# A change to a kernel

A Trainium2 kernel in raw Bass. Each change is traced through the code before it is run; then its result is given, and at the end why.

## The inputs

The reference program's inputs, by name, type and shape:

~~~text
x: float32 [64, 32, 128]
ctx_1024: float32 [64, 257, 128]
L0_xattn_Wv: float32 [128, 128]
L0_xattn_Wk: float32 [128, 128]
L0_xattn_Wq: float32 [128, 128]
L0_xattn_Wo: float32 [128, 128]
L0_xattn_bo: float32 [128]
L0_attn_W_dkv: float32 [128, 32]
L0_attn_W_uk: float32 [32, 512]
L0_attn_W_uv: float32 [32, 512]
L0_attn_W_dq: float32 [128, 64]
L0_attn_W_uq: float32 [64, 512]
L0_attn_W_qr: float32 [64, 256]
L0_attn_W_kr: float32 [128, 32]
L0_attn_W_out: float32 [512, 128]
L0_attn_idx_wq: float32 [128, 256]
L0_attn_idx_wk: float32 [128, 64]
L0_attn_idx_w: float32 [4]
L0_attn_raw_delta: float32 [16]
L0_ffn_w_router: float32 [8, 128]
L0_ffn_w_gate: float32 [8, 352, 128]
L0_ffn_w_up: float32 [8, 352, 128]
L0_ffn_w_down: float32 [8, 128, 352]
~~~

## The kernel

This version passes the check below. Parts that the changes do not touch are left out, as marked.

~~~python
import concourse.bass as bass
from concourse import mybir
from contextlib import ExitStack
import math
F32 = mybir.dt.float32
F32R = mybir.dt.float32r
ALU = mybir.AluOpType
ACT = mybir.ActivationFunctionType
AX = mybir.AxisListType
# ... lines 10 to 17 stand in the diff
NH, DH, DR = 8, 64, 32
CKV, CQ = 32, 64
E, I = 8, 352
TB = 4
U = E * I // 128
PARTS = 3
STARTS = [n for n in range(U) if n == 0 or 128 * n // I != (128 * n - 128) // I or (128 * n + 127) // I != (128 * n - 1) // I]
Q = len(STARTS)
def run_of(n):
    return max(q for q in range(Q) if STARTS[q] <= n)
# ... lines 28 to 31 left out
def bc(ap, shape):
    return ap.broadcast_to(shape)
def f(ap):
# ... lines 35 to 41 stand in the diff
        def sb(name, shape, dt=F32, stack=held):
            return stack.enter_context(nc.sbuf_tensor(name, shape, dt))
        def sem(name):
            return held.enter_context(nc.semaphore(name))
        X = sb("X", [128, T, D])
        I128 = sb("I128", [128, 128])
# ... lines 48 to 55 left out
        WA = sb("WA", [CQ, NH, 2, 32])
        Wvo = sb("Wvo", [128, 2, D])
        cosT = sb("cosT", [128, 16])
        sinT = sb("sinT", [128, 16])
# ... lines 60 to 66 stand in the diff
        GH, GL = sb("GH", [128, U, 128], F32R), sb("GL", [128, U, 128], F32R)
        UH, UL = sb("UH", [128, U, 128], F32R), sb("UL", [128, U, 128], F32R)
        WH, WL = sb("WH", [128, U, D], F32R), sb("WL", [128, U, D], F32R)
# ... lines 70 to 84 stand in the diff
        OT = sb("OT", [128, 128], F32, first)
        WqS, WkS, WvS, WoS = (sb(n, [128, 128], F32, first) for n in ("WqS", "WkS", "WvS", "WoS"))
        boB = sb("boB", [128, D], F32, first)
        HM = sb("HM", [128, G], F32, first)
        small = sb("small", [128, 6, 16], F32, first)
        cpos, spos = sb("cpos", [128, 16], F32, first), sb("spos", [128, 16], F32, first)
# ... lines 91 to 97 stand in the diff
        xl = sb("xl", [128, 2, 128], F32, second)
        xlT = sb("xlT", [128, 2, 128], F32, second)
        cqT = sb("cqT", [CQ, 2, 128], F32, second)
        RR = sb("RR", [128, 2, 9, 32], F32, second)
        AB = sb("AB", [128, 2, 9, 32], F32, second)
        EX = sb("EX", [128, 2, 9, 32], F32, second)
        LG = sb("LG", [128, 2, 9, 32], F32, second)
        SPL = sb("SPL", [128, 2, 9, 2, 16], F32, second)
        MC = sb("MC", [128, 2, 9, 2, 16], F32, second)
        MS = sb("MS", [128, 2, 9, 2, 16], F32, second)
        TT = sb("TT", [128, 2, 10, 2, 32], F32, second)
        XT = sb("XT", [128, 2, 5, 128], F32, second)
        SS = sb("SS", [128, 2, 8, 32], F32, second)
        SD = sb("SD", [128, 2, 8, 32], F32, second)
        SE = sb("SE", [128, 2, 8, 32], F32, second)
        SN = sb("SN", [128, 2, 8, 32], F32, second)
        PTb = sb("PTb", [128, 2, 8, 32], F32, second)
        CKB = sb("CKB", [128, 2, 4, 32], F32, second)
        nm8 = sb("nm8", [128, 2, 8], F32, second)
# ... lines 117 to 131 stand in the diff
        hH, hL = sb("hH", [128, 6, 512], F32R), sb("hL", [128, 6, 512], F32R)
        YS = sb("YS", [128, 512])
        PS = held.enter_context(nc.psum_tensor("PS", [128, 8, 512], F32))
        bank = [PS[:, i, :] for i in range(8)]
        in_x = [sem(f"in_x{n}") for n in range(4)]
        in_ident, in_sa, in_wqk, in_attn, in_moe, in_rot = (sem("in_" + n) for n in ("ident", "sa", "wqk", "attn", "moe", "rot"))
        in_ctx = [sem(f"in_ctx{j}") for j in range(4)]
        ln_step, std_ready, ln_out = sem("ln_step"), sem("std_ready"), sem("ln_out")
        x1_stats, x2_stats = sem("x1_stats"), sem("x2_stats")
        ln_turned, ln_copied = sem("ln_turned"), sem("ln_copied")
        q_ready, q_scaled = sem("q_ready"), sem("q_scaled")
        pad_set = sem("pad_set")
        x_biased = sem("x_biased")
        rot_step, rot_act = sem("rot_step"), sem("rot_act")
        absorbed, absorbed_out = sem("absorbed"), sem("absorbed_out")
        in_sel = sem("in_sel")
# ... lines 148 to 153 stand in the diff
            sem("o_summed"), sem("wo_done"), sem("x1_ready"))
        b = {n: sem("b_" + n) for n in (
            "xl", "turned", "xlT", "cqT", "kv", "q", "rr", "abs", "exp", "ln", "copied", "sp", "mc", "ms",
            "rot", "dup", "T", "xt_a", "xt_v", "s", "ss", "max", "sub", "se", "sum", "inv", "norm", "pt", "pv",
            "os", "o", "x2", "pe_ready", "kr", "ckv", "blocks")}
        c = {n: sem("c_" + n) for n in (
            "xe", "turned", "xeT", "xeH", "xeL", "logits", "tk", "pair", "comb", "combT", "ct", "cbm", "cb",
# ... lines 161 to 168 stand in the diff
            return 2 * i + s - 1
        LN_STEPS = 8
        def finish_norm(v, n):
            done = [LN_STEPS * n]
            def step(ins):
                ins.then_inc(ln_step, 1)
                done[0] += 1
                return done[0]
            half, dif, dev = lnt[:, 0, :], lnt[:, 1, :], lnt[:, 2, :]
# ... lines 178 to 194 left out
        def _(sp):
            sp.dma_start(small[:, 0, :], bc(raw_delta.unsqueeze(0), [128, 16])).then_inc(in_rot, 16)
            for dst, src in ((cpos, cos_pos), (spos, sin_pos), (BM, own_sequence)):
                sp.dma_start(dst[:, :], src).then_inc(in_rot, 16)
# ... lines 199 to 211 stand in the diff
                sp.dma_start(dst, src).then_inc(in_attn, 16)
# ... lines 213 to 218 stand in the diff
            sp.dma_start(UW[:, :, :], w_up).then_inc(in_moe, 16)
            sp.dma_start(DW[:, :, :], w_down).then_inc(in_moe, 16)
            sp.dma_start(wrT[:, :], w_router).then_inc(in_moe, 16)
            sp.dma_start(rank[:, :], expert_rank).then_inc(in_moe, 16)
            with sp.Fori(2, T) as i:
                for j in range(4):
                    load_ctx(4 * i + j, j)
            sp.wait_ge(x1_stats, 2 * T)
            sp.dma_start(SEL[:, :, :], expert_sel).then_inc(in_sel, 16)
            sp.sem_inc(out_free, 1)
            with sp.Fori(0, TB) as tb:
                sp.wait_ge(c["out"], 4 * tb + 4)
                sp.dma_start(out[bass.ds(tb * 512, 512), :].rearrange("(t p) d -> p t d", p=128), OUT[:, :, :]).then_inc(stored, 16)
                sp.wait_ge(stored, 16 * tb + 16)
# ... lines 233 to 252 stand in the diff
                if counts(k):
                    g.wait_ge(o_summed, k)
                g.tensor_tensor(O2[:, :, :], OM[:, 0:2, :], OM[:, 2:4, :], ALU.add).then_inc(o_halved, 1)
                g.wait_ge(o_halved, k + 1)
                if j == 0 and counts(unit):
# ... lines 258 to 268 stand in the diff
            for j in range(4):
                mask_queries(j, j)
            g.wait_ge(ln_out, T)
            for n in range(4):
# ... lines 273 to 278 stand in the diff
                for j in range(4):
                    step(4 * i + j, j, i)
            for k in range(B - 4, B):
                step(k, k % 4, T - 1, True)
            sum_heads(B - 1, 3, T - 1)
            g.wait_ge(in_sel, 16)
            g.tensor_copy(SELr[:, :, :], SEL[:, :, :]).then_inc(sel_ready, 1)
            def first_stage(i):
                for s in range(2):
# ... lines 288 to 291 left out
                    g.tensor_tensor(CKB[:, s, :, :], bc(TT[:, s, 8, 0, :].unsqueeze(1), [128, 4, 32]),
                                    bc(BM[:, :].unsqueeze(2), [128, 4, 32]), ALU.mult).then_inc(b["blocks"], 1)
                for s in range(2):
                    w = first_of(i, s)
                    g.wait_ge(b["sp"], w)
                    full = [128, 9, 2, 16]
                    g.tensor_tensor(MS[:, s, :, :, :], SPL[:, s, :, :, :], bc(sinT[:, :].unsqueeze(1).unsqueeze(1), full), ALU.mult).then_inc(b["ms"], 1)
# ... lines 299 to 314 left out
            def weighted(tb, n):
                q = run_of(n)
                at = U * tb + n
                g.wait_ge(c["cb"], Q * tb + q + 1)
                g.wait_ge(c["hu"], at + 1)
                if counts(at - 1):
# ... lines 321 to 327 stand in the diff
                for n in range(U):
                    weighted(tb, n)
        @block.scalar
        def _(a):
            a.wait_ge(in_rot, 64)
            a.activation(small[:, 1, :], small[:, 0, :], ACT.Exp, scale=-1.0).then_inc(rot_act, 1)
# ... lines 334 to 336 left out
            a.wait_ge(in_wqk, 96)
            root(a, 0)
            def normed_out(n):
                a.wait_ge(ln_turned, n + 1)
                a.activation(XLT[:, 512 * n:512 * n + 512], bank[n][:, :], ACT.Copy).then_inc(ln_copied, 1)
            def scale_queries(n):
# ... lines 343 to 385 stand in the diff
                for j in range(4):
                    step(4 * i + j, j)
            for k in range(B - 4, B):
                step(k, k % 4, True)
            root(a, 1)
            def normed_turned(i):
                for s in range(2):
                    a.wait_ge(b["turned"], first_of(i, s))
                    a.activation(xlT[:, s, :], bank[s][:, 0:128], ACT.Copy).then_inc(b["xlT"], 1)
            def softmax_exp(i):
                for s in range(2):
                    a.wait_ge(b["sub"], second_of(i, s))
                    a.activation(SE[:, s, :, :], SD[:, s, :, :], ACT.Exp, scale=(DH + DR) ** -0.5).then_inc(b["se"], 1)
            def softplus_exp(i):
                for s in range(2):
# ... lines 401 to 403 left out
                    a.activation(RR[:, s, 0:8, :], q[:, :, 1, :], ACT.Copy).then_inc(b["rr"], 1)
# ... lines 405 to 408 left out
                    a.activation(EX[:, s, :, :], AB[:, s, :, :], ACT.Exp, scale=-1.0).then_inc(b["exp"], 1)
            def softplus_log(i):
                for s in range(2):
                    w = first_of(i, s)
                    a.wait_ge(b["exp"], w)
                    a.activation(LG[:, s, :, :], EX[:, s, :, :], ACT.Ln, bias=1.0).then_inc(b["ln"], 1)
                for s in range(2):
                    q = bank[2 + s][:, :].rearrange("p (h c d) -> p h c d", c=2, d=32)
                    a.activation(TT[:, s, 0:8, 0, :], q[:, :, 0, :], ACT.Copy).then_inc(b["copied"], 1)
# ... lines 418 to 457 left out
            def spread(tb, q):
                a.wait_ge(c["cbm"], Q * tb + q + 1)
# ... lines 460 to 462 left out
                a.activation(CB[:, q % 2, :], bank[7][:, :], ACT.Copy).then_inc(c["cb"], 1)
            def hidden_high(tb, n):
# ... lines 465 to 469 left out
                a.activation(hH[:, slot(o), :], hc[:, o % 2, :], ACT.Copy).then_inc(c["hH"], 1)
            def summed(tb):
                a.wait_ge(c["down"], U * tb)
                a.activation(YS[:, :], bank[6][:, :], ACT.Copy).then_inc(c["ys"], 1)
            def block_of(tb, first=False):
                for n in range(U):
                    if n in STARTS and not (first and n == 0):
                        spread(tb, run_of(n))
                    gated(tb, n)
                    if n == 3 and not first:
                        summed(tb)
# ... lines 481 to 487 stand in the diff
                        hidden_high(tb, n)
            block_of(0, True)
            with a.Fori(1, TB) as tb:
# ... lines 491 to 495 left out
        def _(v):
# ... lines 497 to 499 left out
            v.tensor_scalar(sm(1), sm(1), 1.0, None, ALU.add).then_inc(rot_step, 1)
# ... lines 501 to 503 left out
            v.tensor_scalar(sm(2), sm(2), -math.pi, math.pi / 2, ALU.mult, ALU.add).then_inc(rot_step, 1)
            v.wait_ge(rot_step, 3)
            v.scalar_tensor_tensor(out=sm(4), in0=sm(2), scalar=-1.0, in1=sm(2), op0=ALU.mult, op1=ALU.max).then_inc(rot_step, 1)
            v.wait_ge(rot_step, 4)
            v.tensor_scalar(sm(4), sm(4), -1.0, math.pi / 2, ALU.mult, ALU.add).then_inc(rot_step, 1)
            v.wait_ge(rot_act, 3)
            v.scalar_tensor_tensor(out=sm(1), in0=sm(3), scalar=-2.0, in1=sm(5), op0=ALU.mult, op1=ALU.mult).then_inc(rot_step, 1)
            v.scalar_tensor_tensor(out=sm(2), in0=sm(3), scalar=2.0, in1=sm(3), op0=ALU.mult, op1=ALU.mult).then_inc(rot_step, 1)
# ... lines 512 to 514 left out
            v.tensor_tensor(cosT[:, :], cpos[:, :], sm(2), ALU.mult).then_inc(rot_step, 1)
            v.tensor_tensor(sm(0), spos[:, :], sm(1), ALU.mult).then_inc(rot_step, 1)
            v.tensor_tensor(sinT[:, :], spos[:, :], sm(2), ALU.mult).then_inc(rot_step, 1)
            v.tensor_tensor(sm(3), cpos[:, :], sm(1), ALU.mult).then_inc(rot_step, 1)
            v.wait_ge(rot_step, 12)
            v.tensor_tensor(cosT[:, :], cosT[:, :], sm(0), ALU.subtract).then_inc(rot_step, 1)
            v.tensor_tensor(sinT[:, :], sinT[:, :], sm(3), ALU.add).then_inc(rot_step, 1)
            for t in range(T):
                if t % 4 == 0:
                    v.wait_ge(in_x[t // 4], 16)
                v.bn_stats(ST[:, t, :], X[:, t, :]).then_inc(x1_stats, 1)
            v.wait_ge(x1_stats, T)
            finish_norm(v, 0)
            for t in range(T):
                v.tensor_scalar(XL[:, t, :], X[:, t, :], mean[:, t:t + 1], rstd[:, t:t + 1], ALU.subtract, ALU.mult).then_inc(ln_out, 1)
            def maxima(k):
                if counts(4 * k):
                    v.wait_ge(exped, 4 * k)
# ... lines 533 to 590 stand in the diff
            v.tensor_copy(Wvo[:, :, :].rearrange("p r n -> p (r n)"), bank[6][:, 0:256]).then_inc(absorbed_out, 1)
            v.wait_ge(x_biased, 4)
            for k in range(4):
                step(k, k, 0)
            with v.Fori(1, T - 1) as i:
                for j in range(4):
# ... lines 597 to 603 stand in the diff
            finish_norm(v, 1)
            def normed_tiles(i):
                for s in range(2):
                    t = 2 * i + s
                    v.tensor_scalar(xl[:, s, :], X[:, bass.ds(t, 1), :].rearrange("p t d -> p (t d)"),
                                    mean[:, bass.ds(t, 1)], rstd[:, bass.ds(t, 1)], ALU.subtract, ALU.mult).then_inc(b["xl"], 1)
            def centred_scores(i):
                for s in range(2):
# ... lines 612 to 616 left out
                    v.tensor_reduce(nm8[:, s, :], SS[:, s, :, :], AX.X, ALU.max).then_inc(b["max"], 1)
                    v.wait_ge(b["max"], w)
                    v.tensor_tensor(SD[:, s, :, :], SS[:, s, :, :], bc(nm8[:, s, :].unsqueeze(2), [128, 8, 32]), ALU.subtract).then_inc(b["sub"], 1)
# ... lines 620 to 623 left out
            def keys_and_values(i):
                for s in range(2):
                    v.tensor_copy(RR[:, s, 8, :], bank[s][:, 256 + CKV:256 + CKV + DR]).then_inc(b["kr"], 1)
                    v.tensor_copy(TT[:, s, 8:10, 0, :], bc(bank[s][:, 256:256 + CKV].unsqueeze(1), [128, 2, 32])).then_inc(b["ckv"], 1)
            def probabilities(i):
                for s in range(2):
                    w = second_of(i, s)
                    v.wait_ge(b["se"], w)
                    v.tensor_reduce(s8[:, s, :], SE[:, s, :, :], AX.X, ALU.add).then_inc(b["sum"], 1)
# ... lines 633 to 660 left out
            def residual2(i):
                for s in range(2):
                    v.wait_ge(b["o"], second_of(i, s))
                    xt = X[:, bass.ds(2 * i + s - 2, 1), :].rearrange("p t d -> p (t d)")
                    v.tensor_tensor(xt, bank[6 + s][:, 128:256], xt, ALU.add).then_inc(b["x2"], 1)
                for s in range(2):
                    v.wait_ge(b["x2"], second_of(i, s))
                    xt = X[:, bass.ds(2 * i + s - 2, 1), :].rearrange("p t d -> p (t d)")
# ... lines 669 to 701 left out
                v.tensor_scalar(xe[:, t, :], X[:, t, :], mean[:, t:t + 1], rstd[:, t:t + 1], ALU.subtract, ALU.mult).then_inc(c["xe"], 1)
# ... lines 703 to 754 left out
            def result(tb):
                v.wait_ge(c["yT"], tb)
                v.wait_ge(out_free, tb)
                for n in range(4):
                    v.tensor_tensor(OUT[:, n, :], bank[5][:, 128 * n:128 * n + 128],
                                    X[:, bass.ds(4 * (tb - 1) + n, 1), :].rearrange("p t d -> p (t d)"), ALU.add).then_inc(c["out"], 1)
# ... lines 761 to 774 left out
        def _(t):
            t.wait_ge(in_ident, 16)
            def turn_x(n):
                for m in range(4):
                    t.wait_ge(ln_out, 4 * n + m + 1)
                    ins = t.transpose(bank[n][:, 128 * m:128 * m + 128], XL[:, 4 * n + m, :], I128[:, :])
                ins.then_inc(ln_turned, 1)
# ... lines 782 to 789 stand in the diff
            project_queries(3)
            def absorb():
                t.wait_ge(in_attn, 16 * 6)
                for h in range(NH):
                    ins = t.matmul(bank[5][0:CQ, 32 * h:32 * h + 32], uqT[:, h, :], ukT[:, h, :], start=True, stop=True)
                ins.then_inc(absorbed, 1)
                t.wait_ge(v_copied, 2)
                for h in range(NH):
                    hp, r = h // 2, h % 2
                    ins = t.matmul(bank[6][32 * hp:32 * hp + 32, 128 * r:128 * r + 128], uvT[:, h, :], woutS[:, h, :], start=True, stop=True)
                ins.then_inc(absorbed, 1)
            def project_keys(k, j, unit):
                t.wait_ge(in_ctx[j % 4], 16 * (unit + j // 4) + 16)
                if counts(k):
# ... lines 804 to 817 stand in the diff
                t.wait_ge(k_copied, k + 1)
                if counts(4 * k):
# ... lines 820 to 875 stand in the diff
            t.wait_ge(q_scaled, 4)
            score(0, 0)
            project_keys(2, 2, 0)
# ... lines 879 to 883 left out
            with t.Fori(1, T - 1) as i:
                for j in range(4):
                    step(4 * i + j, j, i)
# ... lines 887 to 892 stand in the diff
            def turn_normed(i):
                for s in range(2):
                    t.wait_ge(b["xl"], first_of(i, s))
                    t.transpose(bank[s][:, 0:128], xl[:, s, :], I128[:, :]).then_inc(b["turned"], 1)
            def latent_scores(i):
                for s in range(2):
# ... lines 899 to 902 left out
                    for j in range(4):
                        for r in range(2):
                            rows, q = slice(64 * r, 64 * r + 64), slice(32 * j, 32 * j + 32)
                            ins = t.matmul(bank[4 + 2 * r + s][32 * j:32 * j + 32, 0:128],
                                           XT[rows, s, 4, q], XT[rows, s, 0:4, q], start=True, stop=True)
                    ins.then_inc(b["s"], 1)
# ... lines 909 to 918 left out
            def weigh_compressed(i):
                for s in range(2):
                    t.wait_ge(b["blocks"], second_of(i, s))
                    t.wait_ge(b["pt"], second_of(i, s))
                    for r in range(2):
                        probs = PTb[:, s, 4 * r:4 * r + 4, :].rearrange("p h q -> p (h q)")
                        ins = t.matmul(bank[4 + s][:, 256 + 128 * r:384 + 128 * r], probs,
                                       CKB[:, s, :, :].rearrange("p j d -> p (j d)"), start=True, stop=True)
                    ins.then_inc(b["pv"], 1)
            def latent_out(i):
                for s in range(2):
                    t.wait_ge(b["os"], second_of(i, s))
                    for r in range(2):
                        ins = t.matmul(bank[6 + s][:, 128:256], OS[:, s, r, :], Wvo[:, r, :], start=(r == 0), stop=(r == 1))
                    ins.then_inc(b["o"], 1)
            def turn_rotated(i):
                for s in range(2):
                    t.wait_ge(b["dup"], first_of(i, s))
                    t.wait_ge(b["copied"], first_of(i, s))
                    for n in range(5):
                        src = TT[:, s, 2 * n:2 * n + 2, :, :].rearrange("p h c d -> p (h c d)")
                        dst = bank[2 + s][:, 128 * n:128 * n + 128] if n < 4 else bank[4 + s][:, 128:256]
                        ins = t.transpose(dst, src, I128[:, :])
# ... lines 942 to 965 left out
            def route(n):
                t.wait_ge(c["xeT"], n + 1)
                for m in range(4 * n, 4 * n + 4):
                    ins = t.matmul(bank[4][:, E * m:E * m + E], xeT[:, 128 * m:128 * m + 128], wrT[:, :], start=True, stop=True)
                ins.then_inc(c["logits"], 1)
            for n in range(4):
                for m in range(4):
                    t.wait_ge(c["xe"], 4 * n + m + 1)
                    ins = t.transpose(bank[n][:, 128 * m:128 * m + 128], xe[:, 4 * n + m, :], I128[:, :])
# ... lines 975 to 982 left out
            def gate_and_up(tb, n):
                at = U * tb + n
                xh, xl_ = xeH[:, bass.ds(512 * tb, 512)], xeL[:, bass.ds(512 * tb, 512)]
                for name, wh, wl, bk in (("gate", GH, GL, n % 2), ("up", UH, UL, 2 + n % 2)):
                    if counts(at - 1):
                        t.wait_ge(c["silu"] if name == "gate" else c["hu"], at - 1)
                    for q, (w_, x_) in enumerate(((wh, xh), (wl, xh), (wh, xl_))):
                        ins = t.matmul(bank[bk][:, :], w_[:, n, :], x_, start=(q == 0), stop=(q == 2))
                    ins.then_inc(c[name], 1)
            def down(tb, n):
# ... lines 993 to 998 left out
                for q, (w_, h_) in enumerate(((WH, hH), (WL, hH), (WH, hL))):
                    ins = t.matmul(bank[6][:, :], w_[:, o, :], h_[:, slot(o), :], start=(o == 0 and q == 0),
                                   stop=(o == U - 1 and q == 2))
                ins.then_inc(c["down"], 1)
            def turn_back(tb):
                t.wait_ge(c["ys"], tb)
                t.wait_ge(out_free, tb)
                for n in range(4):
                    ins = t.transpose(bank[5][:, 128 * n:128 * n + 128], YS[:, 128 * n:128 * n + 128], I128[:, :])
                ins.then_inc(c["yT"], 1)
            def block_of(tb, first=False):
                for n in range(U):
# ... lines 1011 to 1013 left out
                    if first and n == 1:
                        t.wait_ge(c["comb"], 5)
                        t.wait_ge(c["zero"], 1)
                        turn_weights(0)
                        turn_weights(1)
                        t.wait_ge(c["ct"], 1)
                        spread(tb, 0)
                    if first and n == 2:
                        for m in (2, 3):
                            t.wait_ge(c["ct"], m - 1)
                            turn_weights(m)
                    if n >= 3 or not first:
                        down(tb, n)
                    if n == 6 and not first:
# ... lines 1028 to 1034 stand in the diff
            t.wait_ge(c["xeL"], 4)
            block_of(0, True)
            with t.Fori(1, TB) as tb:
                block_of(tb)
# ... lines 1039 to 1041 left out
def kernel(x, ctx_1024, L0_xattn_Wv, L0_xattn_Wk, L0_xattn_Wq, L0_xattn_Wo, L0_xattn_bo, L0_attn_W_dkv, L0_attn_W_uk,
           L0_attn_W_uv, L0_attn_W_dq, L0_attn_W_uq, L0_attn_W_qr, L0_attn_W_kr, L0_attn_W_out, L0_attn_idx_wq,
           L0_attn_idx_wk, L0_attn_idx_w, L0_attn_raw_delta, L0_ffn_w_router, L0_ffn_w_gate, L0_ffn_w_up, L0_ffn_w_down):
    import numpy as np
    import concourse.bacc as bacc
    from concourse.bass_utils import run_bass_kernel_spmd
# ... lines 1048 to 1060 stand in the diff
        "w_kv": np.concatenate([a(L0_attn_W_dkv), a(L0_attn_W_kr)], axis=1),
        "w_uqT": a(L0_attn_W_uq).reshape(CQ, NH, DH).transpose(2, 1, 0),
        "w_ukT": a(L0_attn_W_uk).reshape(CKV, NH, DH).transpose(2, 1, 0),
        "w_uvT": a(L0_attn_W_uv).reshape(CKV, NH, DH).transpose(2, 1, 0),
        "w_qr": a(L0_attn_W_qr).reshape(CQ, NH, DR),
        "w_out": a(L0_attn_W_out).reshape(NH, DH, D).transpose(1, 0, 2),
        "raw_delta": a(L0_attn_raw_delta),
        "w_router": a(L0_ffn_w_router).T,
        "w_gate": a(L0_ffn_w_gate).transpose(2, 0, 1).reshape(D, U, 128),
        "w_up": a(L0_ffn_w_up).transpose(2, 0, 1).reshape(D, U, 128),
        "w_down": a(L0_ffn_w_down).transpose(0, 2, 1).reshape(U, 128, D).transpose(1, 0, 2),
        "ident": np.eye(128, dtype=np.float32),
        "head_mask": ((p[:, None] // XD) % G == np.arange(G)[None, :]).astype(np.float32),
        "cos_pos": np.cos(angle).astype(np.float32),
        "sin_pos": np.sin(angle).astype(np.float32),
        "own_sequence": (p[:, None] // L == np.arange(4)[None, :]).astype(np.float32),
        "expert_rank": np.tile(E - np.arange(E, dtype=np.float32), (128, 1)),
        "expert_sel": chosen,
    }
    arrays = {n: np.ascontiguousarray(v) for n, v in arrays.items()}
# ... lines 1081 to 1086 stand in the diff
~~~

## The check

Each version is built for the chip and then run in the instruction-level simulator with its race detector on. The run must end, and the outputs must be finite and agree with the reference within bounds. A version can fail by a data race, a semaphore race, a deadlock, NaN or inf, wrong values, a read of memory that it has not written, or a refusal by the build. The simulator fills memory that was never written with NaN and refuses most reads of bytes that still belong to an earlier tile. The race detector takes semaphore waits and drains, with what follows from them, as order. Queue order serves between TensorE's matmuls and transposes, except in the row-tile case below; on another engine it does not order a compute instruction's write after an earlier compute instruction's read, whatever the distance. It also counts as data races, when nothing orders them, two engines on one PSUM bank and 32-partition quadrant, reads included; two matmuls from different row tiles of one tiling mode into one bank and quadrant; and two Pool instructions in which different Q7 cores both read or both write the same 16 partitions, the cores being counted from each operand's start partition. A wait on an engine's compute instruction covers its earlier compute instructions. Most reads of SBUF or PSUM bytes last written under another tensor's name are refused, padding included.

## Change 1, to the kernel above

~~~diff
--- before.py
+++ after.py
@@ -10,8 +10,7 @@
 B, L, D = 64, 32, 128
 S = 257
 SP = 258
-SQ = 260
-KC = SP // 3
+KC = 128
 XH, XD = 16, 8
 G = 4
 T = B * L // 128
@@ -35,7 +34,7 @@
     return ap.bitcast(F32)
 def counts(value):
     return not isinstance(value, int) or value > 0
-def build(nc, x, ctxT, wq, wk, wv, wo, bo, w_dq, w_kv, w_uqT, w_ukT, w_uvT, w_qr, w_out, raw_delta,
+def build(nc, x, ctxT, ctx_last, v_last, wq, wk, wv, wo, bo, w_dq, w_kv, w_uqT, w_ukT, w_uvT, w_qr, w_out, raw_delta,
           w_router, w_gate, w_up, w_down, ident, head_mask, cos_pos, sin_pos, own_sequence, expert_rank, expert_sel, out):
     held = ExitStack()
     with held:
@@ -60,7 +59,7 @@
         BM = sb("BM", [128, 4])
         wrT = sb("wrT", [128, E])
         rank = sb("rank", [128, E])
-        SELr = sb("SELr", [32, Q, 128], F32R)
+        SELr = sb("SELr", [128, Q, 128], F32R)
         GW = sb("GW", [128, U, 128])
         UW = sb("UW", [128, U, 128])
         DW = sb("DW", [128, U, D])
@@ -70,15 +69,20 @@
         first = ExitStack()
         XL = sb("XL", [128, T, D], F32, first)
         XLT = sb("XLT", [128, T * 128], F32, first)
-        CR = sb("CR", [128, 4, SP], F32, first)
-        KS = sb("KS", [128, 2, SP], F32, first)
-        V = sb("V", [KC, 4, 3, D], F32, first)
+        CR = sb("CR", [128, 4, S], F32, first)
+        KS = sb("KS", [128, 2, S], F32, first)
+        V = sb("V", [KC, 4, 2, D], F32, first)
         QM = sb("QM", [128, 4, G, L], F32, first)
-        PR = sb("PR", [128, 2, G, SQ], F32, first)
-        PT = sb("PT", [KC, 3, 512], F32, first)
+        PR = sb("PR", [128, 2, G, SP], F32, first)
+        HALF = sb("HALF", [128, 2, SP // 2], F32, first)
+        PT = sb("PT", [KC, 2, 512], F32, first)
+        CL = sb("CL", [128, B], F32, first)
+        VL = sb("VL", [B, D], F32, first)
+        VLB = sb("VLB", [128, B, D], F32, first)
+        PL = sb("PL", [128, 2, G, L], F32, first)
         nmax = sb("nmax", [128, G], F32, first)
         rsum, rinv = sb("rsum", [128, 2, G], F32, first), sb("rinv", [128, G], F32, first)
-        RI = sb("RI", [128, G, L], F32, first)
+        RI = sb("RI", [128, 2, G, L], F32, first)
         RM = sb("RM", [128, G, L], F32, first)
         OM = sb("OM", [128, G, L], F32, first)
         O2 = sb("O2", [128, 2, L], F32, first)
@@ -91,7 +95,7 @@
         uqT = sb("uqT", [DH, NH, CQ], F32, first)
         ukT = sb("ukT", [DH, NH, CKV], F32, first)
         uvT = sb("uvT", [DH, NH, CKV], F32, first)
-        woutS = PT[0:DH, 0:2, :].rearrange("p a n -> p (a n)").rearrange("p (h d) -> p h d", h=NH)
+        woutS = PT[0:DH, :, :].rearrange("p a n -> p (a n)").rearrange("p (h d) -> p h d", h=NH)
         first.close()
         OUT = sb("OUT", [128, 4, D])
         second = ExitStack()
@@ -117,15 +121,15 @@
         s8 = sb("s8", [128, 2, 8], F32, second)
         r8 = sb("r8", [128, 2, 8], F32, second)
         OS = sb("OS", [128, 2, 2, 128], F32, second)
-        SEL = sb("SEL", [32, Q, 128], F32, second)
+        SEL = sb("SEL", [128, Q, 128], F32, second)
         second.close()
         xe = sb("xe", [128, T, 128])
         xeH, xeL = sb("xeH", [128, T * 128], F32R), sb("xeL", [128, T * 128], F32R)
         tk = sb("tk", [128, 10, T, E])
         tm = sb("tm", [128, 8, T])
         cHi = sb("cHi", [128, T, E], F32R)
-        comb = sb("comb", [128, T, 32])
-        CT = sb("CT", [32, T * 128], F32R)
+        comb = xe
+        CT = sb("CT", [128, T * 128], F32R)
         hidden = sb("hidden", [128, 4, 2, 512])
         CB, sg, hu, hc = (hidden[:, n, :, :] for n in range(4))
         xeT = hidden[:, 2:4, :, :].rearrange("p a b n -> p (a b n)")
@@ -148,6 +152,8 @@
         sel_ready, wqr_in = sem("sel_ready"), sem("wqr_in")
         qm_ready, k_proj, v_proj, k_copied, v_copied = sem("qm_ready"), sem("k_proj"), sem("v_proj"), sem("k_copied"), sem("v_copied")
         scores, max_ready, exped, sums_inv = sem("scores"), sem("max_ready"), sem("exped"), sem("sums_inv")
+        p_halved, p_summed, last_ready = sem("p_halved"), sem("p_summed"), sem("last_ready")
+        in_last, vl_proj, vl_copied, vl_stored, in_vl = (sem(n) for n in ("in_last", "vl_proj", "vl_copied", "vl_stored", "in_vl"))
         p_turned, pt_act, pt_dve, i_spread, r_turned, r_copied = (sem("p_turned"), sem("pt_act"), sem("pt_dve"),
             sem("i_spread"), sem("r_turned"), sem("r_copied"))
         pv_done, o_masked, o_halved, o_summed, wo_done, x1_ready = (sem("pv_done"), sem("o_masked"), sem("o_halved"),
@@ -161,8 +167,6 @@
             "zero", "gate", "up", "silu", "hu", "hc", "hH", "hL", "down", "ys", "yT", "out", "w_hi", "w_lo")}
         stored, out_free = sem("stored"), sem("out_free")
         PAIRS = T // 2
-        def turned_bank(j, ch):
-            return bank[4 + (3 * j + ch) % 2]
         def first_of(i, s):
             return 2 * i + s + 1
         def second_of(i, s):
@@ -199,13 +203,14 @@
             for n in range(4):
                 sp.dma_start(X[:, 4 * n:4 * n + 4, :], x[512 * n:512 * n + 512, :].rearrange("(t p) d -> p t d", p=128)).then_inc(in_x[n], 16)
             sp.dma_start(I128[:, :], ident).then_inc(in_ident, 16)
+            sp.dma_start(CL[:, :], ctx_last).then_inc(in_last, 16)
             for dst, src in ((WqS, wq), (WkS, wk), (WvS, wv), (WoS, wo), (HM, head_mask)):
                 sp.dma_start(dst[:, :], src).then_inc(in_wqk, 16)
             sp.dma_start(boB[:, :], bc(bo.unsqueeze(0), [128, D])).then_inc(in_wqk, 16)
             def load_ctx(k, j):
                 if not isinstance(k, int) or k >= 4:
                     sp.wait_ge(v_proj, k - 3)
-                sp.dma_start(CR[:, j, 0:S], ctxT[:, bass.ds(k * S, S)]).then_inc(in_ctx[j], 16)
+                sp.dma_start(CR[:, j, :], ctxT[:, bass.ds(k * S, S)]).then_inc(in_ctx[j], 16)
             for j in range(4):
                 load_ctx(j, j)
             for dst, src in ((uqT[:, :, :], w_uqT), (ukT[:, :, :], w_ukT), (uvT[:, :, :], w_uvT), (woutS, w_out)):
@@ -213,6 +218,12 @@
             sp.dma_start(WA[:, :, 1, :], w_qr).then_inc(wqr_in, 16)
             sp.dma_start(WkvS[:, :], w_kv).then_inc(in_attn, 16)
             sp.dma_start(WdqS[:, :], w_dq).then_inc(in_attn, 16)
+            sp.wait_ge(vl_copied, 1)
+            sp.dma_start(v_last, VL[:, :]).then_inc(vl_stored, 16)
+            sp.wait_ge(vl_stored, 16)
+            for n in range(4):
+                own = v_last[16 * n:16 * n + 16, :].unsqueeze(0)
+                sp.dma_start(VLB[:, 16 * n:16 * n + 16, :], bc(own, [128, 16, D])).then_inc(in_vl, 16)
             for j in range(4):
                 load_ctx(4 + j, j)
             sp.dma_start(GW[:, :, :], w_gate).then_inc(in_moe, 16)
@@ -233,20 +244,31 @@
                 sp.sem_inc(out_free, 1)
         @block.gpsimd
         def _(g):
-            g.memset(CR[:, :, S:SP], 0.0).then_inc(pad_set, 1)
-            g.memset(PR[:, :, :, S:SQ], 0.0).then_inc(pad_set, 1)
+            g.memset(PR[:, :, :, S:SP], 0.0).then_inc(pad_set, 1)
             queries = XL[:, :, :].rearrange("p t d -> p (t d)")
             def mask_queries(k, j):
                 if counts(4 * k - 12):
                     g.wait_ge(scores, 4 * k - 12)
                 g.tensor_tensor(QM[:, j, :, :], bc(queries[:, bass.ds(k * L, L)].unsqueeze(1), [128, G, L]),
                                 bc(HM[:, :].unsqueeze(2), [128, G, L]), ALU.mult).then_inc(qm_ready, 1)
-            def spread_inverses(k):
+            def halve(k, j):
+                g.wait_ge(exped, 4 * k + 2)
+                if counts(k):
+                    g.wait_ge(p_summed, k)
+                half = SP // 2
+                g.tensor_tensor(HALF[:, :, :], PR[:, j % 2, 0:2, 0:half], PR[:, j % 2, 0:2, half:SP], ALU.add).then_inc(p_halved, 1)
+            def last_key(k, j):
+                g.wait_ge(exped, 4 * k + 4)
+                if counts(k - 1):
+                    g.wait_ge(pv_done, k - 1)
+                own = VLB[:, bass.ds(k, 1), :].rearrange("p b (g d) -> p (b g) d", g=G)
+                g.tensor_tensor(PL[:, j % 2, :, :], own, bc(PR[:, j % 2, :, S - 1:S], [128, G, L]), ALU.mult).then_inc(last_ready, 1)
+            def spread_inverses(k, j):
                 g.wait_ge(sums_inv, k + 1)
-                if counts(k):
-                    g.wait_ge(r_turned, k)
+                if counts(k - 1):
+                    g.wait_ge(r_turned, k - 1)
                 shape = [128, G, 4, XD]
-                g.tensor_tensor(RI[:, :, :].rearrange("p g (h d) -> p g h d", d=XD), bc(BM[:, :].unsqueeze(1).unsqueeze(3), shape),
+                g.tensor_tensor(RI[:, j % 2, :, :].rearrange("p g (h d) -> p g h d", d=XD), bc(BM[:, :].unsqueeze(1).unsqueeze(3), shape),
                                 bc(rinv[:, :].unsqueeze(2).unsqueeze(3), shape), ALU.mult).then_inc(i_spread, 1)
             def sum_heads(k, j, unit):
                 g.wait_ge(o_masked, k + 1)
@@ -258,11 +280,13 @@
                     g.wait_ge(wo_done, unit)
                 g.tensor_tensor(OT[:, L * j:L * j + L], O2[:, 0, :], O2[:, 1, :], ALU.add).then_inc(o_summed, 1)
             def step(k, j, unit, last=False):
-                spread_inverses(k)
+                halve(k, j)
+                last_key(k, j)
+                spread_inverses(k, j)
+                if not last:
+                    mask_queries(k + 4, j)
                 if not isinstance(k, int) or k >= 1:
                     sum_heads(k - 1, (j - 1) % 4, unit - (j == 0))
-                if not last:
-                    mask_queries(k + 4, j)
             g.wait_ge(in_wqk, 96)
             g.wait_ge(in_rot, 64)
             g.wait_ge(q_scaled, 1)
@@ -273,6 +297,8 @@
                 s = slice(4 * n, 4 * n + 4)
                 g.tensor_tensor(X[:, s, :], X[:, s, :], bc(boB[:, :].unsqueeze(1), [128, 4, D]), ALU.add).then_inc(x_biased, 1)
             g.wait_ge(q_scaled, 4)
+            g.wait_ge(in_vl, 64)
+            g.wait_ge(pad_set, 1)
             for k in range(4):
                 step(k, k, 0)
             with g.Fori(1, T - 1) as i:
@@ -321,7 +347,8 @@
                     g.wait_ge(c["hL"], at - 1)
                 g.tensor_tensor(hc[:, n % 2, :], hu[:, n % 2, :], CB[:, q % 2, :], ALU.mult).then_inc(c["hc"], 1)
             g.wait_ge(b["x2"], T)
-            g.memset(comb[:, :, 2 * E:32], 0.0).then_inc(c["zero"], 1)
+            g.wait_ge(c["turned"], 4)
+            g.memset(comb[:, :, 2 * E:128], 0.0).then_inc(c["zero"], 1)
             for n in range(U):
                 weighted(0, n)
             with g.Fori(1, TB) as tb:
@@ -343,43 +370,54 @@
                 a.wait_ge(q_ready, n + 1)
                 a.activation(XL[:, 4 * n:4 * n + 4, :].rearrange("p t d -> p (t d)"), bank[n][:, :], ACT.Copy,
                              scale=XD ** -0.5).then_inc(q_scaled, 1)
+            a.wait_ge(vl_proj, 1)
+            a.activation(VL[:, :], bank[6][0:B, 0:D], ACT.Copy).then_inc(vl_copied, 1)
             normed_out(0)
             for n in range(1, 4):
                 normed_out(n)
                 scale_queries(n - 1)
             scale_queries(3)
+            def k_copy(k, j):
+                a.wait_ge(k_proj, k + 1)
+                if counts(4 * k - 4):
+                    a.wait_ge(scores, 4 * k - 4)
+                a.activation(KS[:, j % 2, :], bank[7][:, 0:S], ACT.Copy).then_inc(k_copied, 1)
             def v_copy(k, j):
                 a.wait_ge(v_proj, k + 1)
                 if counts(k - 3):
                     a.wait_ge(pv_done, k - 3)
-                a.activation(V[:, j, :, :].rearrange("p c d -> p (c d)"), bank[6][0:KC, 0:3 * D], ACT.Copy).then_inc(v_copied, 1)
-            def exps(k, j, groups):
-                if 0 in groups:
-                    if counts(3 * k - 3):
-                        a.wait_ge(p_turned, 3 * k - 3)
-                    if counts(k - 1):
-                        a.wait_ge(sums_inv, k - 1)
-                for gr in groups:
+                a.activation(V[:, j, :, :].rearrange("p c d -> p (c d)"), bank[6][:, 0:2 * D], ACT.Copy).then_inc(v_copied, 1)
+            def exps(k, j):
+                if counts(k - 1):
+                    a.wait_ge(p_turned, 2 * k - 2)
+                    a.wait_ge(p_halved, k - 1)
+                    a.wait_ge(last_ready, k - 1)
+                    a.wait_ge(sums_inv, k - 1)
+                for gr in range(G):
                     a.wait_ge(max_ready, 4 * k + gr + 1)
-                    a.activation(PR[:, j % 2, gr, 0:S], bank[gr][:, 0:S], ACT.Exp, bias=nmax[:, gr:gr + 1],
-                                 accum_out=rsum[:, j % 2, gr:gr + 1]).then_inc(exped, 1)
-            def turned_copy(k, j):
-                a.wait_ge(p_turned, 3 * k + 2)
+                    src, bias = bank[gr][:, 0:S], nmax[:, gr:gr + 1]
+                    if gr < 2:
+                        a.activation(PR[:, j % 2, gr, 0:S], src, ACT.Exp, bias=bias).then_inc(exped, 1)
+                    else:
+                        a.activation(PR[:, j % 2, gr, 0:S], src, ACT.Exp, bias=bias, accum_out=rsum[:, j % 2, gr:gr + 1]).then_inc(exped, 1)
+            def turned_copy(k):
+                a.wait_ge(p_turned, 2 * k + 2)
                 if counts(k):
                     a.wait_ge(pv_done, k)
-                a.activation(PT[:, 1, :], turned_bank(j, 1)[0:KC, :], ACT.Copy).then_inc(pt_act, 1)
+                a.activation(PT[:, 1, :], bank[5][:, :], ACT.Copy).then_inc(pt_act, 1)
             def step(k, j, last=False):
-                more = not last or k + 1 < B
-                if more:
-                    exps(k + 1, j + 1, (0,))
+                if not last or k + 1 < B:
+                    exps(k + 1, j + 1)
+                turned_copy(k)
+                if not last or k + 3 < B:
+                    k_copy(k + 3, j + 3)
                 if not last or k + 2 < B:
                     v_copy(k + 2, (j + 2) % 4)
-                if more:
-                    exps(k + 1, j + 1, (1, 2, 3))
-                turned_copy(k, j)
             for k in range(2):
+                k_copy(k, k)
                 v_copy(k, k)
-            exps(0, 0, (0, 1, 2, 3))
+            exps(0, 0)
+            k_copy(2, 2)
             for k in range(4):
                 step(k, k)
             with a.Fori(1, T - 1) as i:
@@ -481,7 +519,7 @@
                     if first and n in (1, 2):
                         for m in (2 * n - 2, 2 * n - 1):
                             a.wait_ge(c["combT"], m + 1)
-                            a.activation(CT[:, 512 * m:512 * m + 512], bank[4 + m % 2][0:32, :], ACT.Copy).then_inc(c["ct"], 1)
+                            a.activation(CT[:, 512 * m:512 * m + 512], bank[4 + m % 2][:, :], ACT.Copy).then_inc(c["ct"], 1)
                         if n == 1:
                             spread(tb, 0)
                     if n >= 2 or not first:
@@ -533,58 +571,46 @@
                 for gr in range(G):
                     v.wait_ge(scores, 4 * k + gr + 1)
                     v.tensor_reduce(nmax[:, gr:gr + 1], bank[gr][:, 0:S], AX.X, ALU.max, negate=True).then_inc(max_ready, 1)
-            def k_copy(k, j):
-                v.wait_ge(k_proj, k + 1)
-                if counts(4 * k - 4):
-                    v.wait_ge(scores, 4 * k - 4)
-                v.tensor_copy(KS[:, j % 2, :], bank[7][:, 0:SP]).then_inc(k_copied, 1)
-            def inverses_copy(k):
-                v.wait_ge(r_turned, k + 1)
+            def turned_copy(k):
+                v.wait_ge(p_turned, 2 * k + 1)
                 if counts(k):
-                    v.wait_ge(o_masked, k)
-                v.tensor_copy(RM[:, :, :].rearrange("p h q -> p (h q)"), bank[6][:, 384:512]).then_inc(r_copied, 1)
+                    v.wait_ge(pv_done, k)
+                v.tensor_copy(PT[:, 0, :], bank[4][:, :]).then_inc(pt_dve, 1)
             def invert_sums(k, j):
+                v.wait_ge(p_halved, k + 1)
+                v.tensor_reduce(rsum[:, j % 2, 0:2], HALF[:, :, :], AX.X, ALU.add).then_inc(p_summed, 1)
+                v.wait_ge(p_summed, k + 1)
                 v.wait_ge(exped, 4 * k + 4)
                 if counts(k):
                     v.wait_ge(i_spread, k)
                 v.reciprocal(rinv[:, :], rsum[:, j % 2, :]).then_inc(sums_inv, 1)
-            def turned_copy(k, j, ch):
-                v.wait_ge(p_turned, 3 * k + ch + 1)
+            def own_blocks(k):
+                v.wait_ge(r_turned, k + 1)
                 if counts(k):
-                    v.wait_ge(pv_done, k)
-                v.tensor_copy(PT[:, ch, :], turned_bank(j, ch)[0:KC, :]).then_inc(pt_dve, 1)
-            def own_blocks(k):
+                    v.wait_ge(o_masked, k)
+                v.tensor_copy(RM[:, :, :].rearrange("p h q -> p (h q)"), bank[7][:, 0:128]).then_inc(r_copied, 1)
                 v.wait_ge(pv_done, k + 1)
                 v.wait_ge(r_copied, k + 1)
                 if counts(k):
-                    v.wait_ge(o_summed, k)
+                    v.wait_ge(o_halved, k)
                 v.tensor_tensor(OM[:, :, :], bank[7][:, 384:512].rearrange("p (h q) -> p h q", h=G), RM[:, :, :],
                                 ALU.mult).then_inc(o_masked, 1)
             def residual(unit):
                 v.wait_ge(wo_done, unit + 1)
                 xt = X[:, bass.ds(unit, 1), :].rearrange("p t d -> p (t d)")
-                v.tensor_tensor(xt, bank[6][:, 384:512], xt, ALU.add).then_inc(x1_ready, 1)
+                v.tensor_tensor(xt, bank[7][:, 128:256], xt, ALU.add).then_inc(x1_ready, 1)
                 v.wait_ge(x1_ready, unit + 1)
                 v.bn_stats(ST[:, bass.ds(unit, 1), :].rearrange("p t s -> p (t s)"), xt).then_inc(x1_stats, 1)
             def step(k, j, unit, last=False):
-                later = not isinstance(k, int) or k >= 1
-                if later:
-                    turned_copy(k - 1, (j - 1) % 4, 2)
-                if j == 1 and (not isinstance(unit, int) or unit >= 1):
-                    residual(unit - 1)
                 invert_sums(k, j)
                 if not last or k + 1 < B:
                     maxima(k + 1)
-                if later:
+                if not isinstance(k, int) or k >= 1:
                     own_blocks(k - 1)
-                turned_copy(k, j, 0)
-                if not last or k + 3 < B:
-                    k_copy(k + 3, j + 3)
-                inverses_copy(k)
-            k_copy(0, 0)
-            k_copy(1, 1)
+                if j == 1 and (not isinstance(unit, int) or unit >= 1):
+                    residual(unit - 1)
+                turned_copy(k)
             maxima(0)
-            k_copy(2, 2)
             v.wait_ge(absorbed, 1)
             v.tensor_copy(WA[:, :, 0, :], bank[5][0:CQ, 0:NH * 32].rearrange("p (h d) -> p h d", h=NH)).then_inc(absorbed_out, 1)
             v.wait_ge(absorbed, 2)
@@ -597,7 +623,6 @@
                     step(4 * i + j, j, i)
             for k in range(B - 4, B):
                 step(k, k % 4, T - 1, True)
-            turned_copy(B - 1, 3, 2)
             own_blocks(B - 1)
             residual(T - 1)
             v.wait_ge(x1_stats, 2 * T)
@@ -782,8 +807,10 @@
             def project_queries(n):
                 t.wait_ge(ln_copied, n + 1)
                 t.matmul(bank[n][:, :], WqS[:, :], XLT[:, 512 * n:512 * n + 512], start=True, stop=True).then_inc(q_ready, 1)
+            t.wait_ge(in_last, 16)
+            t.wait_ge(in_wqk, 96)
+            t.matmul(bank[6][0:B, 0:D], CL[:, :], WvS[:, :], start=True, stop=True).then_inc(vl_proj, 1)
             turn_x(0)
-            t.wait_ge(in_wqk, 96)
             for n in range(1, 4):
                 turn_x(n)
                 project_queries(n - 1)
@@ -804,14 +831,16 @@
                     t.wait_ge(k_copied, k)
                 if counts(k - 3):
                     t.wait_ge(o_masked, k - 3)
-                t.matmul(bank[7][:, 0:SP], WkS[:, :], CR[:, j % 4, :], start=True, stop=True).then_inc(k_proj, 1)
+                if j == 4 and counts(unit):
+                    t.wait_ge(x1_ready, unit)
+                t.matmul(bank[7][:, 0:S], WkS[:, :], CR[:, j % 4, :], start=True, stop=True).then_inc(k_proj, 1)
             def project_values(k, j):
                 if counts(k):
                     t.wait_ge(v_copied, k)
-                if counts(k - 2):
-                    t.wait_ge(r_copied, k - 2)
-                for ch in range(3):
-                    ins = t.matmul(bank[6][0:KC, D * ch:D * ch + D], CR[:, j, KC * ch:KC * ch + KC], WvS[:, :], start=True, stop=True)
+                else:
+                    t.wait_ge(vl_copied, 1)
+                for ch in range(2):
+                    ins = t.matmul(bank[6][:, D * ch:D * ch + D], CR[:, j, KC * ch:KC * ch + KC], WvS[:, :], start=True, stop=True)
                 ins.then_inc(v_proj, 1)
             def score(k, j):
                 t.wait_ge(qm_ready, k + 1)
@@ -820,56 +849,49 @@
                     t.wait_ge(exped, 4 * k)
                 for gr in range(G):
                     rows = slice(32 * gr, 32 * gr + 32)
-                    t.matmul(bank[gr][:, 0:SP], QM[rows, j % 4, :, :].rearrange("p h q -> p (h q)"), KS[rows, j % 2, :],
+                    t.matmul(bank[gr][:, 0:S], QM[rows, j % 4, :, :].rearrange("p h q -> p (h q)"), KS[rows, j % 2, :],
                              start=True, stop=True).then_inc(scores, 1)
             def turn(k, j, ch):
                 t.wait_ge(exped, 4 * k + 4)
-                if ch == 0:
-                    if counts(k):
-                        t.wait_ge(pt_act, k)
-                elif counts(2 * k + ch - 1):
-                    t.wait_ge(pt_dve, 2 * k + ch - 1)
+                if counts(k):
+                    t.wait_ge(pt_act if ch else pt_dve, k)
                 for gr in range(G):
-                    ins = t.transpose(turned_bank(j, ch)[0:KC, 128 * gr:128 * gr + 128],
+                    ins = t.transpose(bank[4 + ch][:, 128 * gr:128 * gr + 128],
                                       PR[:, j % 2, gr, KC * ch:KC * ch + KC], I128[:, :])
                 ins.then_inc(p_turned, 1)
-            def turn_inverses(k):
+            def turn_inverses(k, j):
                 t.wait_ge(i_spread, k + 1)
-                t.wait_ge(v_copied, min(k + 3, B) if isinstance(k, int) else k + 3)
-                t.transpose(bank[6][:, 384:512], RI[:, :, :].rearrange("p g r -> p (g r)"), I128[:, :]).then_inc(r_turned, 1)
+                t.transpose(bank[7][:, 0:128], RI[:, j % 2, :, :].rearrange("p g r -> p (g r)"), I128[:, :]).then_inc(r_turned, 1)
             def weigh(k, j):
                 t.wait_ge(k_copied, min(k + 4, B) if isinstance(k, int) else k + 4)
                 if counts(k):
                     t.wait_ge(o_masked, k)
+                t.wait_ge(last_ready, k + 1)
+                t.matmul(bank[7][:, 384:512], PL[:, j % 2, :, :].rearrange("p g d -> p (g d)"), I128[:, :], start=True, stop=False)
                 t.wait_ge(pt_act, k + 1)
-                t.wait_ge(pt_dve, 2 * k + 2)
-                for ch in range(3):
+                t.wait_ge(pt_dve, k + 1)
+                for ch in range(2):
                     for gr in range(G):
                         ins = t.matmul(bank[7][32 * gr:32 * gr + 32, 384:512], V[:, j, ch, 32 * gr:32 * gr + 32],
-                                       PT[:, ch, 128 * gr:128 * gr + 128], start=(ch == 0), stop=(ch == 2))
+                                       PT[:, ch, 128 * gr:128 * gr + 128], start=False, stop=(ch == 1))
                 ins.then_inc(pv_done, 1)
             def project_out(unit):
                 t.wait_ge(o_summed, 4 * unit + 4)
-                t.wait_ge(r_copied, min(4 * unit + 5, B) if isinstance(unit, int) else 4 * unit + 5)
-                t.matmul(bank[6][:, 384:512], OT[:, :], WoS[:, :], start=True, stop=True).then_inc(wo_done, 1)
+                t.matmul(bank[7][:, 128:256], OT[:, :], WoS[:, :], start=True, stop=True).then_inc(wo_done, 1)
             def step(k, j, unit, last=False):
                 if not last or k + 1 < B:
                     score(k + 1, j + 1)
-                if not last or k + 2 < B:
-                    if j == 1 and (not isinstance(unit, int) or unit >= 1):
-                        t.wait_ge(x1_ready, unit)
-                    project_values(k + 2, (j + 2) % 4)
                 if not isinstance(k, int) or k >= 1:
                     weigh(k - 1, (j - 1) % 4)
+                    if j == 1 and (not isinstance(unit, int) or unit >= 1):
+                        project_out(unit - 1)
+                    turn_inverses(k - 1, (j - 1) % 4)
                 turn(k, j, 0)
                 turn(k, j, 1)
+                if not last or k + 2 < B:
+                    project_values(k + 2, (j + 2) % 4)
                 if not last or k + 3 < B:
                     project_keys(k + 3, j + 3, unit)
-                turn(k, j, 2)
-                turn_inverses(k)
-                if j == 0 and (not isinstance(unit, int) or unit >= 1):
-                    project_out(unit - 1)
-            t.wait_ge(pad_set, 2)
             for k in range(2):
                 project_keys(k, k, 0)
                 project_values(k, k)
@@ -887,6 +909,7 @@
             for k in range(B - 4, B):
                 step(k, k % 4, T - 1, True)
             weigh(B - 1, 3)
+            turn_inverses(B - 1, 3)
             project_out(T - 1)
             t.wait_ge(wqr_in, 16)
             t.wait_ge(x1_ready, T)
@@ -1028,7 +1051,7 @@
                         turn_back(tb)
             def turn_weights(m):
                 for n in range(4):
-                    ins = t.transpose(bank[4 + m % 2][0:32, 128 * n:128 * n + 128], comb[:, 4 * m + n, :], I128[:, :])
+                    ins = t.transpose(bank[4 + m % 2][:, 128 * n:128 * n + 128], comb[:, 4 * m + n, :], I128[:, :])
                 ins.then_inc(c["combT"], 1)
             t.wait_ge(c["w_lo"], PARTS * E)
             t.wait_ge(sel_ready, 1)
@@ -1048,13 +1071,14 @@
     a = lambda v: np.asarray(v)
     p = np.arange(128)
     angle = (p[:, None] % L) * (1.0 / 10000.0 ** (2.0 * np.arange(16) / DR))[None, :]
-    chosen = np.zeros((32, Q, 128), np.float32)
+    chosen = np.zeros((128, Q, 128), np.float32)
     for q, n in enumerate(STARTS):
         e = (128 * n + p) // I
         chosen[e, q, p] = chosen[E + e, q, p] = 1.0
     arrays = {
         "x": a(x).reshape(B * L, D),
         "ctxT": a(ctx_1024).transpose(2, 0, 1).reshape(D, B * S),
+        "ctx_last": a(ctx_1024)[:, S - 1, :].T,
         "wq": a(L0_xattn_Wq).T, "wk": a(L0_xattn_Wk).T, "wv": a(L0_xattn_Wv).T, "wo": a(L0_xattn_Wo).T,
         "bo": a(L0_xattn_bo),
         "w_dq": a(L0_attn_W_dq),
@@ -1081,6 +1105,7 @@
     nc = bacc.Bacc("TRN2", target_bir_lowering=False, num_devices=1)
     aps = {n: nc.dram_tensor(n, v.shape, mybir.dt.from_np(v.dtype), kind="ExternalInput").ap() for n, v in arrays.items()}
     aps["out"] = nc.dram_tensor("out", (B * L, D), F32, kind="ExternalOutput").ap()
+    aps["v_last"] = nc.dram_tensor("v_last", (B, D), F32, kind="Internal").ap()
     build(nc, **aps)
     r = run_bass_kernel_spmd(nc, [arrays], core_ids=[0])
     return r.results[0]["out"].reshape(B, L, D)
~~~

### Trace

1. Hunks in order.
- Constants: `SQ` is dropped and `KC` becomes 128.
- `build` gains `ctx_last` and `v_last`.
- `SELr` and `SEL` go to 128 rows.
- Buffers: `CR`, `KS`, `V`, `PR`, `PT` are reshaped; `HALF`, `CL`, `VL`, `VLB`, `PL` are added; `RI` is doubled.
- `comb = xe`; `CT` gets 128 rows.
- New semaphores: `p_halved`, `p_summed`, `last_ready`, `in_last`, `vl_*`, `in_vl`.
- SP: loads `CL`, stores `VL` to DRAM, broadcasts it into `VLB`.
- Pool: `halve`, `last_key`, double `RI`, reordered step, zeroing of `comb[:, :, 16:128]`.
- ACT: `VL` copy, takes over `k_copy` from DVE, one turned copy.
- DVE: reduces `HALF`, copies `PT[:, 0]`, reads inverses and residual from bank 7.
- PE: last-key projection, two key chunks, `PL` matmul opening the bank 7 group, inverses and `wo` output moved to bank 7.
- Host: `chosen`, `ctx_last`, internal `v_last`.

2. Space. Q is 14 (starts 0, 2, 3, 5, 6, 8, 9 and those plus 11). Printed lasting tensors per partition: X 8192, I128 512, WA 2048, Wvo 1024, small ones 208, SELr 7168, GW/UW/DW 33792, the six split weights 67584. Total: 120528. First scope: XL and XLT 16384, CR 4112, KS 2056, V 4096, QM 2048, PR 8256, HALF 1032, PT 4096, CL and VL 768, VLB 32768, PL 1024, nmax/rsum/rinv 64, RI 1024, RM/OM/O2 1280, OT 512, four weights 2048, boB 512, HM/small/cpos/spos 528, uqT/ukT/uvT 4096. Total: 86704. Sum 207232 against about 212,800 (about 208 KiB) leaves about 5,600 bytes for lines 48 to 55, which are left out; the sum cannot be closed. The later set from `OUT` to `YS` is 83968, less than the first scope.

3. Last value row. PE waits `in_last` 16 and `in_wqk` 96, writes `bank[6][0:64, 0:128]`, and ACT copies it after `vl_proj` 1. SP waits `vl_copied` 1, stores, waits `vl_stored` 16, and issues four broadcasts; Pool waits `in_vl` 64. The DRAM read follows the full completion count, as the Trainium skill's DMA page requires. `project_values(0)` waits `vl_copied`, so bank 6 is free. CL and the weights are issued by SP before its wait, so no cycle.

4. Is the pad of `PR` ordered? Pool writes columns 257:258 and waits `pad_set` 1 before `halve`. ACT writes 0:257, and `exps(k)` for a reused slot waits `p_turned`, `p_halved`, `last_ready`, `sums_inv`. The two halves are 129 wide, so every column summed is written. PE reads only columns 0:256, and key 256 is carried by `PL`. Closed.

5. `rsum[:, j % 2, 0:2]` is rewritten by DVE two steps later. `p_halved` k+1 follows `exped` 4k+2, and `exps(k)` waited `sums_inv` k-1, which covers the reciprocal of k-2. The reciprocal waits `p_summed` k+1 and `exped` 4k+4. Closed.

6. Accumulation. `PL` with `start=True` covers all 128 partitions and columns 384:512; the next eight matmuls are `start=False` with no other bank 7 matmul between them on PE. By the PSUM page the first clears the bank's bits and sets its own columns, so the rest add. `PL.T @ I` puts row (g,d), column (h,q) as the masked product needs. All use 128 rows, so no differing row tiles. Values hold.

7. Start-up and deadlock. ACT runs k_copy 0, v_copy 0, k_copy 1, v_copy 1, exps(0), k_copy(2); PE issues score(0) before project_keys(2). `weigh(0)` in PE step 1 needs `k_copied` 4, from ACT step 0 after `k_proj` 4 at the end of PE step 0. `last_key(k)` needs `pv_done` k-1, from PE step k-1. `project_out(0)` in step 5 needs `o_summed` 4, from Pool step 4 after own_blocks(3) in DVE step 4. No cycle shows.

8. Bank 7, middle trip k=9, j=1, unit=2. PE weigh(8) waits `k_copied` 12 and `o_masked` 8. Then project_out(1), turn_inverses(8). DVE own_blocks(8) first waits `r_turned` 9, which follows all those writes. DVE then reads `bank[7][:, 128:256]` in residual(1). PE's next bank 7 write is project_keys(12, 4, 2): it waits `o_masked` 9 and, as `j == 4`, `x1_ready` 2. Residual(1) is finished. ACT's read follows `k_proj` 13. Closed for the steady loop.

9. Does that cover survive in the tail? Step k=61, j=1, unit=15, `last=True`. PE does weigh(60), project_out(14), turn_inverses(60), both turns, project_values(63). `if not last or k + 3 < B` is 64 < 64, false: project_keys is skipped and with it the only `x1_ready` wait there. DVE step 61 runs invert_sums(61), maxima(62), own_blocks(60), residual(14), turned_copy(61). `residual(14)` reads bank 7 after own_blocks(60) has raised `o_masked` to 61.

10. PE step 62 then reaches score(63) and weigh(61). Before the `PL` matmul, weigh(61) waits `k_copied` min(65, 64)=64, `o_masked` 61 and `last_ready` 62. `o_masked` 61 is own_blocks(60), earlier than residual(14). Could another wait imply the residual?
- `k_copied` 64 is ACT step 60.
- `last_ready` 62 is last_key(61), which waits `exped` 248 and `pv_done` 60; halve(61) before it waits `exped` 246 and `p_summed` 61.
- score(63) needs exps(62), which needs `max_ready` 252, from maxima(62), before own_blocks(60) on DVE.
- turn(61, 0) waits `pt_dve` 61, from step 60.
- `pt_dve` 62 comes after residual(14), but weigh waits for it only after the `PL` matmul.

None covers it.

11. So `t.matmul(bank[7][:, 384:512], PL...` and DVE's `bank[7][:, 128:256]` read touch the same bank in all four quadrants with nothing ordering them. Columns differ, yet the PSUM page states that different addresses in one bank and quadrant still collide. At step 63 the predecessor step has no residual, and the final project_out(15) waits `o_summed` 64, so those are clean.

12. Remaining places. The zeroing of `comb` waits `c["turned"]` 4, so PE has read all of `xe`. The lines writing comb's low columns, and those of `spread`, are left out. `OM` waits `o_halved` k, its true reader; `RM` waits `o_masked` k; `RI` and `PL` slots wait for the PE read two steps back.

13. Weighing. The bank 7 pair of weigh(61) and residual(14) is unordered on the printed lines, and a detector that works from waits should report it whatever the timing. No cycle, bad value or illegal operand was found to come earlier; space remains a small unclosed risk. The forecast is a data race near the end of the cross-attention loop.

Verdict before the run: it fails with a data race (chance of passing: 7 in 100).

### Result

The version failed with a data race.

~~~text
PsumBankConflict: PSUM bank conflict (core 0): PE WRITE(PS) and the earlier DVE READ(PS) both use PSUM bank 7, partitions 0-31, and nothing orders them: the earlier instruction is DVE instruction #644 and engine PE is only synchronized with DVE instructions through #643.
Prior Instruction I-2203 : DVE TensorTensor wait:S[wo_done]>=15 out=[dt.float32@X_set+1792:[[2048, 128], [1, 128]]] in=[dt.float32@PS_set+3712:[[4096, 128], [1, 128]], dt.float32@X_set+1792:[[2048, 128], [1, 128]]] op=AluOpType.add  update:S[x1_ready]++1
Current Instruction I-3573 :  PE Matmult wait:S[last_ready]>=62 out=[dt.float32@PS_set+3968:[[4096, 128], [1, 128]]] in=[dt.float32@I128_set:[[128, 128], [1, 128]], dt.float32@PL_set+128:[[256, 128], [1, 128]]] start_tensor_calc=True stop_tensor_calc=False tile_size=(128, 128) tile_position=(0, 0) 
~~~

## Trying a fix

Steps 9 to 11 found this. DVE #644, waiting `wo_done` 15, is `residual(14)`; the PE matmul behind `last_ready` 62 is the `PL` matmul of `weigh(61)`. A repair can restore the `x1_ready` 15 wait where the tail skips `project_keys`, before that write.

~~~diff
--- before.py
+++ after.py
@@ -893,4 +893,6 @@
                 if not last or k + 3 < B:
                     project_keys(k + 3, j + 3, unit)
+                elif j == 1:
+                    t.wait_ge(x1_ready, unit)
             for k in range(2):
                 project_keys(k, k, 0)
~~~

Only k=61 takes the new branch, with unit=15. `residual(14)` raises `x1_ready` to 15 after `project_out(14)` and `turn_inverses(60)`, both already issued on PE, so no cycle forms. The next increment needs `project_out(15)`, later on PE. No space is added. The tail's other bank 7 reads have `o_masked` waits. The remaining risk is a later fault, around `comb = xe` and the wider `SEL`, whose left-out users cannot be checked. Chance of passing: 87 in 100.

The patched version passed the check.

The run confirms that the checker finds no other fault; the patched version was not run on a chip. The patch cures the fault. Standing at the end of PE step 61, its wait also holds back `score(63)`, which leaves bank 7 alone, so that overlap is given up. The forecast's "The tail's other bank 7 reads have `o_masked` waits" is false: ACT's read in `k_copy(63)` is covered by `k_copied` 64, and no PE write of bank 7 follows `residual(15)` in the tail.

## Why change 1 failed

The deciding rule is in the Trainium skill's PSUM page: two engines on one bank and quadrant need an order even at different columns. The page says a TensorE write against a VectorE read raises `PSUM_COLLISION` and mostly spoils the read, so on a chip the result can be wrong when the two overlap; it was not run there.

The kernel before the change put the output of `project_out` in bank 6 and waited `x1_ready` before `project_values(k + 2, ...)`, which still ran at k=61.

The trace in hindsight. Steps 9 and 10 decided it, and both hold. The sums of step 2 recount to 120528, 86704, 207232 and 83968, with about 5,600 bytes left. That step left its total open because of omitted declarations; the kernel reached simulation, so space is settled. The patched version passed, which closes for the checker the deadlock, accumulation and `comb` doubts of steps 6, 7 and 12. Step 12's statement that `c["turned"]` 4 covers all of PE's reads of `xe` rests on an increment that is left out. The trace named no second fault, and the pass of the patched version shows none.

To carry over. When a result moves to another PSUM bank and its protecting wait sits inside a prefetch call, run the last trips where the prefetch is skipped, and check that the next write of that bank there is still ordered after the reader, by its own wait or by what follows from another.
